# A change to a kernel

A Trainium2 kernel in Tile for eight cores. Each change is traced through the code before it is run; then its result is given, and at the end why.

## The inputs

From the reference program:

~~~python
kernel_name = 'mk_prb_d1_jaxref_r8_add70f'
~~~

The reference program's inputs, by name, type and shape, before any split over the cores:

~~~text
L0_attn_hidden_states: bfloat16 [4, 1024, 128]
L0_attn_W_q: bfloat16 [128, 128]
L0_attn_W_k: bfloat16 [128, 128]
L0_attn_W_v: bfloat16 [128, 128]
L0_attn_W_b: bfloat16 [128, 4]
L0_attn_conv_w_q: bfloat16 [128, 4]
L0_attn_conv_w_k: bfloat16 [128, 4]
L0_attn_conv_w_v: bfloat16 [128, 4]
L0_attn_fir_short_w: bfloat16 [4, 32, 3]
L0_attn_fir_long_w: bfloat16 [4, 32, 31]
L0_attn_W_fuse1: bfloat16 [512, 256]
L0_attn_b_fuse1: bfloat16 [256]
L0_attn_W_fuse2: bfloat16 [256, 16]
L0_attn_b_fuse2: bfloat16 [16]
L0_attn_others_log_tau: bfloat16 [4]
L0_attn_norm_w: bfloat16 [32]
L0_attn_W_o: bfloat16 [128, 128]
L0_ffn_Wgate: bfloat16 [128, 8]
L0_ffn_bgate: bfloat16 [8]
L0_ffn_W1: bfloat16 [8, 128, 256]
L0_ffn_b1: bfloat16 [8, 256]
L0_ffn_W2: bfloat16 [8, 128, 256]
L0_ffn_b2: bfloat16 [8, 256]
L0_ffn_Wg: bfloat16 [8, 256, 256]
L0_ffn_bg: bfloat16 [8, 256]
L0_ffn_Wl: bfloat16 [8, 256, 256]
L0_ffn_bl: bfloat16 [8, 256]
L0_ffn_W3: bfloat16 [8, 256, 128]
L0_ffn_b3: bfloat16 [8, 128]
~~~

## The kernel

This version passes the check below.

~~~python
import numpy as np
import ml_dtypes
import concourse.bass as bass
import concourse.tile as tile
from concourse import mybir
from concourse.libnrt import PhysicalAddress
from concourse.replica_groups import get_dma_mask_from_physical, logical_to_physical_core_id
BF = mybir.dt.bfloat16
F32 = mybir.dt.float32
ALU = mybir.AluOpType
AF = mybir.ActivationFunctionType
AX = mybir.AxisListType
POOL = mybir.EngineType.Pool
X = "L0_attn_hidden_states"
LEVELS = (2, 4, 8, 16, 32)
DIAG = 4096.0
HALO = 64
N = 512
def input_shard_spec():
    return {X: (("core_a", "core_b"), "hbm", None)}
def _consts():
    i = np.arange(128)
    r, c = i[:, None], i[None, :]
    blocks = {}
    blocks["ident"] = (r == c) * 1.0
    low = (r == c + 1) & (c % 2 == 0)
    blocks["m2l"] = low * 1.0 + (r == c) / DIAG
    blocks["m2u"] = low.T * 1.0 + (r == c) / DIAG
    blocks["dneg"] = (r == c) * -DIAG
    for b in LEVELS[:4]:
        same = (r // (2 * b)) == (c // (2 * b))
        blocks["mu%d" % b] = (same & ((r // b) % 2 == 0) & ((c // b) % 2 == 1)) * 1.0
    blocks["mA"] = (c >= r) * 1.0
    hb = (r // 32) == (c // 32)
    blocks["bo"] = hb * 1.0
    blocks["bo32"] = hb / 32.0
    blocks["rep"] = (r % 32 == c % 32) * 1.0
    blocks["ones"] = np.ones((128, 128))
    blocks["zero"] = np.zeros((128, 128))
    names = list(blocks)
    arr = np.concatenate([blocks[n] for n in names], axis=1).astype(ml_dtypes.bfloat16)
    return names, np.ascontiguousarray(arr)
def _route(arm, rank):
    me = int(arm) % 128
    base = arm.logical - arm.logical % 8
    phys = logical_to_physical_core_id(base + rank, arm.node_id_4)
    pa = PhysicalAddress.from_phys(phys, node_id=arm.node_id_4)
    return dict(pid=pa.pnc, routing_id=pa.rid, dma_engine_mask=get_dma_mask_from_physical(me, phys))
def kernel(tc, ins, outs):
    nc = tc.nc
    V, S, G, PE, SP = nc.vector, nc.scalar, nc.gpsimd, nc.tensor, nc.sync
    I = {k[3:]: v for k, v in ins.items()}
    x = ins[X]
    out = outs[0]
    names, arr = _consts()
    NCONST = arr.shape[1]
    cdram = nc.inline_tensor(arr, name="kconsts")
    from contextlib import ExitStack
    es = ExitStack()
    with es:
        cp = es.enter_context(tc.tile_pool(name="cp", bufs=1))
        wp = es.enter_context(tc.tile_pool(name="wp", bufs=2))
        psA = es.enter_context(tc.tile_pool(name="psA", bufs=4, space=bass.MemoryType.PSUM))
        psF = es.enter_context(tc.tile_pool(name="psF", bufs=3, space=bass.MemoryType.PSUM))
        psO = es.enter_context(tc.tile_pool(name="psO", bufs=1, space=bass.MemoryType.PSUM))
        dp = es.enter_context(tc.tile_pool(name="dp", bufs=1, space=bass.MemoryType.DRAM))
        def ct(name, shape, dt=BF):
            return cp.tile(shape, dt, name=name)
        def pa(dt=F32):
            return psA.tile([128, 512], dt, name="pa", tag="pa")
        def py_():
            return pa()[:, 0:256]
        def pf(dt=F32):
            return psF.tile([128, 512], dt, name="pf", tag="pf")
        x_h = ct("x_h", [HALO, 128])
        x_snd = ct("x_snd", [HALO, 128])
        recvS = ct("recvS", [128, 128])
        recv = ct("recv", [128, 8, 512])
        out_sb = ct("out_sb", [128, 4, 128])
        x_tm = ct("x_tm", [128, 4, 128])
        SP.dma_start(out=x_tm[:], in_=x[0].rearrange("(p t) d -> p t d", t=4))
        S.dma_start(out=x_snd[:], in_=x[0, 512 - HALO:512, :])
        ltau = ct("ltau", [128, 4])
        S.dma_start(out=ltau[:], in_=I["attn_others_log_tau"][:].partition_broadcast(128))
        wz = ct("wz", [128, 512])
        V.memset(wz[:].bitcast(F32), 0.0)
        G.memset(x_h[:].bitcast(F32), 0.0)
        G.memset(recvS[:].bitcast(F32), 0.0)
        G.memset(recv[:, 0:3].bitcast(F32), 0.0)
        V.memset(recv[:, 3:8].bitcast(F32), 0.0)
        ccm = es.enter_context(tc.collective(replica_groups=[list(range(8))], shared_outs=[x_h[:], recvS[:], recv[:]], sems=3))
        semH, semS, semO = ccm.sems
        S.preload_act_table_set("natural_log_exp_and_others")
        po = psO.tile([128, 512], F32, name="po", tag="po")
        for i in range(11):
            PE.matmul(po[:], lhsT=wz[:, 0:128], rhs=wz[:], start=True, stop=True)
        epsb = ct("epsb", [128, 4], F32)
        for i, v in enumerate((1e-5, 2e-6, 1e-6, 0.0)):
            V.memset(epsb[:, i:i + 1], v)
        def rsqrt(dst, src, ei, tmp):
            n = src.shape[0]
            S.activation(tmp, src, AF.Ln, bias=epsb[0:n, ei:ei + 1])
            return S.activation(dst, tmp, AF.Exp, scale=-0.5)
        cb = ct("cb", [128, NCONST])
        idt = ct("idt", [128, 128])
        SP.dma_start(out=idt[:], in_=cdram[:, 0:128])
        C = {n: cb[:, i * 128:(i + 1) * 128] for i, n in enumerate(names)}
        ident = idt[:]
        C["ident"] = ident
        wqkv = ct("wqkv", [128, 3, 128])
        cw = ct("cw", [128, 3, 512])
        ld = ((0, "attn_W_q", "attn_conv_w_q"), (1, "attn_W_k", "attn_conv_w_k"), (2, "attn_W_v", "attn_conv_w_v"))
        for i, w, c in (ld[1], ld[0], ld[2]):
            SP.dma_start(out=wqkv[:, i, :], in_=I[w][:, :])
            SP.dma_start(out=cw[:, i, :], in_=I[c][:, :].rearrange("c j -> (c j)").partition_broadcast(128))
            if i == 1:
                SP.dma_start(out=cb[:], in_=cdram[:, :])
        wb = ct("wb", [128, 4])
        SP.dma_start(out=wb[:], in_=I["attn_W_b"][:, :])
        wgate = ct("wgate", [128, 8])
        SP.dma_start(out=wgate[:], in_=I["ffn_Wgate"][:, :])
        bgate = ct("bgate", [128, 8])
        SP.dma_start(out=bgate[:], in_=I["ffn_bgate"][:].partition_broadcast(128))
        fsw = ct("fsw", [128, 3])
        flw = ct("flw", [128, 31])
        SP.dma_start(out=fsw[:], in_=I["attn_fir_short_w"][:, :, :].rearrange("h c j -> (h c) j"))
        SP.dma_start(out=flw[:], in_=I["attn_fir_long_w"][:, :, :].rearrange("h c j -> (h c) j"))
        W1 = ct("W1", [128, 8, 256])
        W2 = ct("W2", [128, 8, 256])
        Wg = ct("Wg", [128, 8, 2, 256])
        Wl = ct("Wl", [128, 8, 2, 256])
        W3 = ct("W3", [128, 8, 2, 128])
        b3 = ct("b3", [8, 128])
        wf1 = ct("wf1", [128, 4, 256])
        wf2 = ct("wf2", [128, 2, 16])
        bf2 = ct("bf2", [128, 16])
        nw = ct("nw", [128, 1])
        wo = ct("wo", [128, 128])
        brow = ct("brow", [66, 128])
        def load_ffn(lo, hi):
            SP.dma_start(out=W1[:, lo:hi], in_=I["ffn_W1"][lo:hi].rearrange("e h f -> h e f"))
            SP.dma_start(out=W2[:, lo:hi], in_=I["ffn_W2"][lo:hi].rearrange("e h f -> h e f"))
            for Wt, n in ((Wg, "Wg"), (Wl, "Wl"), (W3, "W3")):
                SP.dma_start(out=Wt[:, lo:hi].rearrange("h e k f -> h (e k) f"), in_=I["ffn_" + n][lo:hi].rearrange("e (k h) f -> h (e k) f", h=128))
        for i, n in enumerate(("b1", "b2", "bg", "bl")):
            SP.dma_start(out=brow[16 * i:16 * i + 16, :], in_=I["ffn_" + n][:, :].rearrange("e (k f) -> (e k) f", f=128))
        SP.dma_start(out=brow[64:66, :], in_=I["attn_b_fuse1"][:].rearrange("(k f) -> k f", f=128))
        load_ffn(0, 2)
        SP.dma_start(out=wf1[:], in_=I["attn_W_fuse1"][:, :].rearrange("(k p) f -> p k f", p=128))
        SP.dma_start(out=wf2[:], in_=I["attn_W_fuse2"][:, :].rearrange("(k p) f -> p k f", p=128))
        SP.dma_start(out=bf2[:], in_=I["attn_b_fuse2"][:].partition_broadcast(128))
        load_ffn(2, 5)
        for h in range(4):
            SP.dma_start(out=nw[32 * h:32 * h + 32, :], in_=I["attn_norm_w"][:].rearrange("(c o) -> c o", o=1))
        SP.dma_start(out=wo[:], in_=I["attn_W_o"][:, :])
        SP.dma_start(out=b3[:], in_=I["ffn_b3"][:, :])
        load_ffn(5, 8)
        for arm in tc.SwitchCoreId([POOL], n=128):
            rank = arm.logical % 8
            if rank % 2 == 0:
                ccm.remote_dma(x_h[:], x_snd[:], remote_sem=semH, **_route(arm, rank + 1))
            else:
                src = logical_to_physical_core_id(arm.logical - 1, arm.node_id_4)
                ne = bin(get_dma_mask_from_physical(src, int(arm) % 128)).count("1")
                ccm.wait_inc(semH, ne, acquire=[x_h[:]])
        hp = tc.high_priority(offset=1000000)
        hp.__enter__()
        st = ct("st", [128, 5, 6], F32)
        mv = ct("mv", [128, 5, 2], F32)
        rstd = ct("rstd", [128, 5], F32)
        for t in range(4):
            V.bn_stats(st[:, t], x_tm[:, t, :])
            V.bn_aggr(mv[:, t], st[:, t])
        lnv = ct("lnv", [128, 5], F32)
        rsqrt(rstd[:, 0:4], mv[:, 0:4, 1], 0, lnv[:, 0:4])
        xn = ct("xn", [128, 5, 128])
        for t in range(4):
            V.tensor_scalar(xn[:, t], x_tm[:, t, :], mv[:, t, 0:1], rstd[:, t:t + 1], ALU.subtract, ALU.mult)
        wf = ct("wf", [128, 3, 4, 128])
        for i in (1, 0, 2):
            G.tensor_mul(wf[:, i], wqkv[:, i, :].unsqueeze(1).to_broadcast([128, 4, 128]),
                         cw[:, i, :].rearrange("p (c j) -> p j c", j=4))
        xnT = ct("xnT", [128, HALO + N])
        xT = ct("xT", [128, N])
        px = pf(BF)
        for t in range(4):
            PE.transpose(px[:, t * 128:(t + 1) * 128], x_tm[:, t], ident)
        S.copy(xT[:].rearrange("d (p t) -> d t p", t=4), px[:].rearrange("d (t p) -> d t p", t=4))
        pn = pa(BF)
        for t in range(4):
            PE.transpose(pn[:, t * 128:(t + 1) * 128], xn[:, t], ident)
        xd = xnT[:, HALO:].rearrange("d (p t) -> d t p", t=4)
        V.tensor_copy(xd[:, 0:2], pn[:, 0:256].rearrange("d (t p) -> d t p", t=2))
        S.copy(xd[:, 2:4], pn[:, 256:512].rearrange("d (t p) -> d t p", t=2))
        for i in range(2):
            PE.matmul(po[:], lhsT=xn[:, 3], rhs=wz[:], start=True, stop=True)
        hst = V.bn_stats(st[0:HALO, 4], x_h[:])
        V.bn_aggr(mv[0:HALO, 4], st[0:HALO, 4])
        hexp = rsqrt(rstd[0:HALO, 4:5], mv[0:HALO, 4:5, 1], 0, lnv[0:HALO, 4:5])
        itau = ct("itau", [128, 4], F32)
        with tc.issue_after(hexp.ins):
            iexp = S.activation(itau[:], ltau[:], AF.Exp, scale=-1.0)
        with tc.issue_after(iexp.ins):
            spre = S.preload_act_table_set("silu_and_others")
        V.tensor_scalar(xn[0:HALO, 4], x_h[:], mv[0:HALO, 4, 0:1], rstd[0:HALO, 4:5], ALU.subtract, ALU.mult)
        xo = xnT[:, HALO:]
        kT = ct("kT", [128, N])
        qT = ct("qT", [128, N])
        VW = 32 + N + 4
        vT = ct("vT", [128, VW])
        def proj_main(i, mk):
            p = mk()
            for j in (3, 2, 1, 0):
                PE.matmul(p[:, 3 - j:], lhsT=wf[:, i, j], rhs=xnT[:, HALO:HALO - 3 + j + N], start=(j == 3), stop=False, skip_group_check=True)
            return p
        def proj_tail(i, p, dst):
            for j in (2, 1, 0):
                PE.matmul(p[:, 0:3 - j], lhsT=wf[:, i, j], rhs=xnT[:, HALO - 3 + j:HALO], start=False, stop=(j == 0), skip_group_check=True)
            return S.activation(dst, p[:], AF.Silu)
        pk = proj_main(1, pa)
        pq = proj_main(0, pa)
        ph = pa(BF)
        PE.transpose(ph[:, 0:HALO], xn[0:HALO, 4], ident[0:HALO, 0:HALO])
        V.tensor_copy(xnT[:, 0:HALO], ph[:, 0:HALO])
        proj_tail(1, pk, kT[:])
        proj_tail(0, pq, qT[:])
        PE.matmul(po[:], lhsT=C["zero"], rhs=xo, start=True, stop=False, skip_group_check=True)
        def tok(ap, t):
            return ap.rearrange("c (p t) -> c t p", t=4)[:, t, :]
        p = pf()
        for t in range(4):
            PE.matmul(p[:, t * 8:(t + 1) * 8], lhsT=tok(xT[:], t), rhs=wgate[:], start=True, stop=True)
        p2 = pf()
        PE.matmul(p2[:, 0:8], lhsT=C["ones"], rhs=wgate[:], start=True, stop=True)
        csg = ct("csg", [128, 8], F32)
        V.tensor_copy(csg[:], p2[:, 0:8])
        bgf = ct("bgf", [128, 8], F32)
        V.tensor_copy(bgf[:], bgate[:])
        gt = ct("gt", [128, 4, 8], F32)
        V.tensor_mul(gt[:], csg[:].unsqueeze(1).to_broadcast([128, 4, 8]), mv[:, 0:4, 0:1].to_broadcast([128, 4, 8]))
        V.tensor_tensor(gt[:], p[:, 0:32].rearrange("p (t e) -> p t e", t=4), gt[:], ALU.subtract)
        V.tensor_mul(gt[:], gt[:], rstd[:, 0:4].unsqueeze(2).to_broadcast([128, 4, 8]))
        V.tensor_add(gt[:], gt[:], bgf[:].unsqueeze(1).to_broadcast([128, 4, 8]))
        m8 = ct("m8", [128, 4, 8], F32)
        for t in range(4):
            V.max(m8[:, t], gt[:, t])
        dd = ct("dd", [128, 4], F32)
        V.tensor_tensor(dd[:], m8[:, :, 0], m8[:, :, 1], ALU.subtract)
        with tc.issue_after(spre.ins):
            S.activation(dd[:], dd[:], AF.Tanh, scale=0.5)
        w2 = ct("w2", [128, 4], F32)
        V.tensor_scalar(w2[:], dd[:], -0.5, 0.5, ALU.mult, ALU.add)
        g1 = ct("g1", [128, 4, 8], F32)
        g2 = ct("g2", [128, 4, 8], F32)
        V.tensor_tensor(g1[:], gt[:], m8[:, :, 0:1].to_broadcast([128, 4, 8]), ALU.is_ge)
        V.tensor_tensor(g2[:], gt[:], m8[:, :, 1:2].to_broadcast([128, 4, 8]), ALU.is_ge)
        V.tensor_mul(g1[:], g1[:], dd[:].unsqueeze(2).to_broadcast([128, 4, 8]))
        V.tensor_mul(g2[:], g2[:], w2[:].unsqueeze(2).to_broadcast([128, 4, 8]))
        comb = ct("comb", [128, 4, 8])
        V.tensor_add(comb[:], g1[:], g2[:])
        def halves(ap, b, which):
            return ap.rearrange("p t (n two b) -> p t n two b", two=2, b=b)[:, :, :, which, :]
        Uo = ct("Uo", [128, 4, 4, 4, 128])
        Yb = ct("Yb", [128, 5, 4, 4, 128])
        def zero_half(ap, b, which):
            f = ap.rearrange("p h t j -> p (h t) j").bitcast(F32)
            return G.memset(halves(f, b // 2, which), 0.0)
        zer = []
        for li, b in enumerate(LEVELS):
            if li < 4:
                zer.append(zero_half(Uo[:, li], b, 0))
                zer.append(zero_half(Yb[:, li], b, 1))
            else:
                zer.append(G.memset(Yb[:, li].bitcast(F32), 0.0))
        for z in zer:
            tc.add_manual_dep(z.ins, hst.ins.name, mybir.DependencyInfo(mybir.DependencyClass.Sync, mybir.DependencyReason.DATA))
        sqk = ct("sqk", [128, N])
        sqq = ct("sqq", [128, N])
        kp = ct("kp", [128, N])
        qn = ct("qn", [128, N])
        I32 = mybir.dt.int32
        def newton(dst, ms, w, nm):
            ni = ct(nm + "i", [128, w], I32)
            ny = ct(nm + "y", [128, w], I32)
            na = ct(nm + "a", [128, w], F32)
            nb = ct(nm + "b", [128, w], F32)
            V.tensor_single_scalar(ni[:], ms.bitcast(I32), 1, ALU.logical_shift_right)
            V.tensor_scalar(ny[:], ni[:], -1.0, 1597463007.0, ALU.mult, ALU.add)
            yc = ny[:].bitcast(F32)
            for k in range(2):
                V.tensor_mul(na[:], yc, yc)
                V.scalar_tensor_tensor(nb[:], na[:], -0.5, ms, ALU.mult, ALU.mult)
                V.scalar_tensor_tensor(dst if k == 1 else yc, nb[:], 1.5, yc, ALU.add, ALU.mult)
        boc = C["bo"].rearrange("p (h c) -> p h c", c=32)[:, :, 0]
        ms = ct("ms", [128, 48], F32)
        th = ct("thb", [128, 16], F32)
        ib = ct("ib", [128, 16], F32)
        pb = pa()
        for t in range(4):
            PE.matmul(pb[:, 4 * t:4 * t + 4], lhsT=xo[:, 128 * t:128 * t + 128], rhs=wb[:], start=True, stop=True)
        with tc.issue_after(spre.ins):
            S.activation(th[:], pb[:, 0:16], AF.Tanh, scale=0.5)
        V.tensor_scalar(th[:], th[:], 0.5, 0.5, ALU.mult, ALU.add)
        V.tensor_scalar(ms[:, 32:48], th[:], 1e-18, None, ALU.max)
        V.reciprocal(ib[:], ms[:, 32:48])
        V.tensor_mul(sqk[:], kT[:], kT[:])
        V.tensor_mul(sqq[:], qT[:], qT[:])
        V.memset(vT[:, 32 + N:], 0.0)
        pv0 = proj_main(2, pf)
        vsilu = proj_tail(2, pv0, vT[:, 32:32 + N])
        p = pf()
        for j in range(4):
            PE.matmul(p[:, 0:32], lhsT=wf[:, 2, j], rhs=xnT[:, HALO - 35 + j:HALO - 3 + j], start=(j == 0), stop=(j == 3))
        with tc.issue_after(vsilu.ins):
            vsilu = S.activation(vT[:, 0:32], p[:, 0:32], AF.Silu)
        ftap = ct("ftap", [128, 34])
        V.tensor_copy(ftap[:, 0:31], flw[:])
        V.tensor_copy(ftap[:, 31:34], fsw[:])
        wcol = ct("wcol", [128, 4, 9])
        V.memset(wcol[:], 0.0)
        p = pa()
        ftm = ct("ftm", [128, 4, 34])
        V.tensor_mul(ftm[:], ftap[:].unsqueeze(1).to_broadcast([128, 4, 34]),
                     C["bo"].rearrange("p (h c) -> p h c", c=32)[:, :, 0:1].to_broadcast([128, 4, 34]))
        PE.matmul(p[:, 0:136], lhsT=C["rep"], rhs=ftm[:].rearrange("p h j -> p (h j)"), start=True, stop=True)
        pw = p[:, 0:136].rearrange("p (h j) -> p h j", h=4)
        for k in range(4):
            ks = slice(32 * k, 32 * k + 32)
            n = 8 if k < 3 else 7
            V.tensor_copy(wcol[ks, :, 0:n], pw[ks, :, k:k + 4 * n - 3:4])
            if k < 3:
                V.tensor_copy(wcol[ks, :, 8:9], pw[ks, :, 31 + k:32 + k])
        wfir = ct("wfir", [128, 36, 32])
        G.tensor_mul(wfir[:], C["rep"][:, 0:32].unsqueeze(1).to_broadcast([128, 36, 32]),
                     wcol[:].rearrange("p h g -> p (h g)").unsqueeze(2).to_broadcast([128, 36, 32]))
        ptk = pa(BF)
        for t in range(4):
            PE.transpose(ptk[:, t * 128:(t + 1) * 128], kT[:, t * 128:(t + 1) * 128], ident)
        p = pa()
        for t in range(4):
            PE.matmul(p[:, 4 * t:4 * t + 4], lhsT=sqk[:, 128 * t:128 * t + 128], rhs=boc, start=True, stop=True)
        for t in range(4):
            PE.matmul(p[:, 16 + 4 * t:16 + 4 * t + 4], lhsT=sqq[:, 128 * t:128 * t + 128], rhs=boc, start=True, stop=True)
        i2 = names.index("m2l")
        pm = {}
        def dneg(h):
            pm[h] = pa()
            PE.matmul(pm[h][:], lhsT=C["dneg"], rhs=ident.unsqueeze(1).to_broadcast([128, 4, 128]), start=True, stop=False, skip_group_check=True)
        V.scalar_tensor_tensor(ms[:, 0:16], p[:, 0:16], 1e-6, ib[:], ALU.add, ALU.mult)
        V.tensor_scalar(ms[:, 16:32], p[:, 16:32], 1e-6, None, ALU.add)
        rr = ct("rr", [128, 48])
        newton(rr[:], ms[:], 48, "n1")
        dneg(0)
        dneg(1)
        Kt = ct("Kt", [128, 4, 128])
        B = ct("B", [128, 4, 4, 64])
        V.tensor_mul(Kt[:].rearrange("p t (h d) -> p t h d", h=4), ptk[:].rearrange("p (t h d) -> p t h d", t=4, h=4)[:, 0:4],
                     rr[:, 0:16].rearrange("p (t h) -> p t h", h=4).unsqueeze(3).to_broadcast([128, 4, 4, 32]))
        p = pa(BF)
        for t in range(4):
            PE.transpose(p[:, t * 128:(t + 1) * 128], Kt[:, t], ident)
        V.tensor_copy(kp[:, 0:256], p[:, 0:256])
        S.copy(kp[:, 256:512], p[:, 256:512])
        rqx = ct("rqx", [128, 16, 32])
        G.tensor_copy(rqx[:], rr[:, 16:32].unsqueeze(2).to_broadcast([128, 16, 32]))
        G.tensor_copy(B[:, :, :, 32:64], Kt[:].rearrange("p t (h d) -> p t h d", h=4))
        bT = ct("bT", [128, 66], F32)
        p = pf(BF)
        PE.transpose(p[:, 0:66], brow[:], ident[0:66, 0:66])
        V.tensor_copy(bT[:], p[:, 0:66])
        sbt = ct("sbt", [128, 16])
        V.tensor_mul(sbt[:], th[:], rr[:, 32:48])
        TTT = ct("TTT", [128, 4, 1024])
        def Tv(h, w):
            return TTT[:, h, 512 * w:512 * w + 512].rearrange("p (t j) -> p t j", t=4)
        nM = ct("nM", [128, 4, 4, 128])
        AT = ct("AT", [128, 4, 4, 128])
        def bct(ap):
            return ap.unsqueeze(1).to_broadcast([128, 4, ap.shape[-1]])
        def mask_half(ap, b, which):
            m = ap.rearrange("p (n two b) -> p n two b", two=2, b=b)[:, :, which, :]
            return m.unsqueeze(1).to_broadcast([128, 4, 128 // (2 * b), b])
        m2lu = cb[:, i2 * 128:(i2 + 2) * 128]
        for h in range(4):
            hs = slice(32 * h, 32 * h + 32)
            if h not in pm:
                dneg(h)
            p = pm[h]
            for t in range(4):
                ts = slice(128 * t, 128 * t + 128)
                PE.matmul(p[:, ts], lhsT=kp[hs, ts], rhs=kp[hs, ts], start=False, stop=True, skip_group_check=True)
            S.activation(nM[:, h].rearrange("p t j -> p (t j)"), p[:], AF.Copy, scale=-1.0)
            V.tensor_mul(TTT[:, h, 0:1024].rearrange("p (w t j) -> p w t j", w=2, t=4),
                         nM[:, h].unsqueeze(1).to_broadcast([128, 2, 4, 128]),
                         m2lu.rearrange("p (w j) -> p w j", w=2).unsqueeze(2).to_broadcast([128, 2, 4, 128]))
            V.tensor_mul(halves(Uo[:, 0, h], 2, 1), halves(nM[:, h], 2, 1), mask_half(C["mu2"], 2, 1))
        for li, b in enumerate(LEVELS[:4]):
            if li >= 1:
                for h in range(4):
                    G.tensor_mul(halves(Uo[:, li, h], b, 1), halves(nM[:, h], b, 1), mask_half(C["mu%d" % b], b, 1))
        p = pf(BF)
        for t in range(4):
            PE.transpose(p[:, t * 128:(t + 1) * 128], vT[:, 32 + t * 128:32 + (t + 1) * 128], ident)
        V.tensor_mul(B[:, :, :, 0:32], p[:].rearrange("p (t h d) -> p t h d", t=4, h=4)[:, 0:4],
                     sbt[:].rearrange("p (t h) -> p t h", h=4).unsqueeze(3).to_broadcast([128, 4, 4, 32]))
        p = pf()
        for t in range(4):
            PE.matmul(p[:, t * 128:(t + 1) * 128], lhsT=rqx[:, 4 * t:4 * t + 4].rearrange("p h c -> p (h c)"), rhs=ident, start=True, stop=True)
        V.tensor_mul(qn[:], qT[:], p[:])
        combT = ct("combT", [8, N])
        p = pf(BF)
        for t in range(4):
            PE.transpose(p[0:8, t * 128:(t + 1) * 128], comb[:, t], ident)
        V.tensor_copy(combT[:].rearrange("e (p t) -> e t p", t=4), p[0:8, :].rearrange("e (t p) -> e t p", t=4))
        cdr = dp.tile([8, N], BF, name="cdr")
        SP.dma_start(out=cdr[:, :], in_=combT[:])
        cbc = ct("cbc", [128, 8, N])
        SP.dma_start(out=cbc[:], in_=cdr[:, :].partition_broadcast(128))
        hp.__exit__(None, None, None)
        def bias(i, e, f):
            c = 16 * i + 2 * e + f
            return bT[:, c:c + 1]
        zz = {}
        ss = {}
        def pick(late):
            return pa() if late else pf()
        def ffn_x(e, late=False):
            z = wp.tile([128, 2, N], BF, name="z", bufs=3)
            zz[e] = z
            for f in range(2):
                fsl = slice(f * 128, (f + 1) * 128)
                p1 = pick(late)
                PE.matmul(p1[:], lhsT=W1[:, e, fsl], rhs=xo, start=True, stop=True)
                x1 = wp.tile([128, N], BF, name="x1", bufs=3)
                S.activation(x1[:], p1[:], AF.Identity, bias=bias(0, e, f))
                p2 = pick(late)
                PE.matmul(p2[:], lhsT=W2[:, e, fsl], rhs=xo, start=True, stop=True)
                if e < EZ:
                    x2 = wp.tile([128, N], BF, name="x2", bufs=3)
                    S.activation(x2[:], p2[:], AF.Identity, bias=bias(1, e, f))
                    G.tensor_mul(z[:, f], x1[:], x2[:])
                else:
                    V.scalar_tensor_tensor(z[:, f], p2[:], bias(1, e, f), x1[:], ALU.add, ALU.mult)
        def ffn_g(e, after, late=False):
            z = zz[e]
            for f in range(2):
                fsl = slice(f * 128, (f + 1) * 128)
                p1 = pf()
                for k in range(2):
                    PE.matmul(p1[:], lhsT=Wg[:, e, k, fsl], rhs=z[:, k], start=(k == 0), stop=(k == 1))
                sg = wp.tile([128, N], BF, name="sg")
                with tc.issue_after(after.ins):
                    act = S.activation(sg[:], p1[:], AF.Silu, bias=bias(2, e, f))
                sc = wp.tile([128, N], BF, name="sc", bufs=4)
                (V if e == 7 else G).tensor_mul(sc[:], sg[:], cbc[:, e])
                ss[e, f] = sc
            return act
        def ffn_l(e, late=False):
            z = zz[e]
            oo = wp.tile([128, 2, N], BF, name="oo")
            for f in range(2):
                fsl = slice(f * 128, (f + 1) * 128)
                p2 = pick(late)
                for k in range(2):
                    PE.matmul(p2[:], lhsT=Wl[:, e, k, fsl], rhs=z[:, k], start=(k == 0), stop=(k == 1))
                V.scalar_tensor_tensor(oo[:, f], p2[:], bias(3, e, f), ss[e, f][:], ALU.add, ALU.mult)
            for t in range(4):
                for f in range(2):
                    PE.matmul(po[:, t * 128:(t + 1) * 128], lhsT=tok(oo[:, f], t), rhs=W3[:, e, f], start=False, stop=False, skip_group_check=True)
        EA, EB, EZ = 3, 5, 3
        ffn_x(0)
        V4 = ct("V4", [128, 4, VW - 4])
        pe4 = pf()
        for h in range(4):
            hs = slice(32 * h, 32 * h + 32)
            p = pf()
            for k in range(4):
                ks = slice(32 * k, 32 * k + 32)
                PE.matmul(p[ks, :], lhsT=ident[hs, hs], rhs=vT[hs, k:k + 512], start=True, stop=True, tile_position=(32 * h, 32 * k))
            S.copy(V4[:, h, 0:512], p[:])
        for h in range(4):
            for k in range(4):
                ks = slice(32 * k, 32 * k + 32)
                PE.matmul(pe4[ks, 32 * h:32 * h + 32], lhsT=ident[:, 32 * h:32 * h + 32], rhs=vT[:, 512 + k:544 + k], start=True, stop=True, tile_position=(0, 32 * k))
        S.copy(V4[:, :, 512:544], pe4[:, 0:128].rearrange("p (h u) -> p h u", h=4))
        fl = ct("fl", [128, N])
        fs = ct("fs", [128, N])
        for dst, gs in ((fs, (8,)), (fl, tuple(range(8)))):
            p = pf()
            for g in gs:
                u = 30 if g == 8 else 2 + 4 * g
                for h in range(4):
                    PE.matmul(p[32 * h:32 * h + 32, :], lhsT=wfir[:, 9 * h + g], rhs=V4[:, h, u:u + N], start=(g == gs[0]), stop=(g == gs[-1]), tile_position=(0, 32 * h), skip_group_check=True)
            S.copy(dst[:], p[:])
        for t in range(4):
            PE.matmul(po[:, t * 128:(t + 1) * 128], lhsT=tok(combT[:], t), rhs=b3[:], start=False, stop=False, skip_group_check=True)
        for h in range(4):
            hs = slice(32 * h, 32 * h + 32)
            p = pf()
            for t in range(4):
                ts = slice(128 * t, 128 * t + 128)
                PE.matmul(p[:, ts], lhsT=kp[hs, ts], rhs=qn[hs, ts], start=True, stop=True)
            ATr = wp.tile([128, N], BF, name="ATr", bufs=4)
            S.copy(ATr[:], p[:])
            G.tensor_mul(AT[:, h], ATr[:].rearrange("p (t j) -> p t j", t=4), bct(C["mA"]))
        ffn_x(1)
        for e in range(EA):
            last_silu = ffn_g(e, spre)
            ffn_x(e + 2)
            ffn_l(e)
        hp = tc.high_priority(offset=1000000)
        hp.__enter__()
        def two(ap, b, which):
            return ap.rearrange("p (n two b) -> p n two b", two=2, b=b)[:, :, which, :]
        def mg_y(li, h):
            b = LEVELS[li]
            py = py_()
            yv = py.rearrange("p (t n b) -> p t n b", t=4, b=b)
            for t in range(4):
                PE.matmul(yv[:, t], lhsT=Uo[:, li, h, t] if b < 32 else nM[:, h, t], rhs=two(Tv(h, 0)[:, t], b, 0), start=True, stop=True)
            if b < 32:
                S.copy(halves(Yb[:, li, h], b, 0), yv)
            else:
                S.copy(Yb[32:64, li, h, :, 0:32], yv[32:64, :, 0])
                S.copy(Yb[96:128, li, h, :, 64:96], yv[96:128, :, 1])
        def mg_z(li, h):
            b = LEVELS[li]
            last = b == 32
            Y = Yb[:, li, h]
            pz = pa()
            pv = pz[:].rearrange("p (w t n b) -> p w t n b", w=2, t=4, b=b)
            for t in range(4):
                if not last:
                    if h % 2 == 0:
                        PE.matmul(pv[:, 0, t], lhsT=ident, rhs=two(Tv(h, 0)[:, t], b, 0), start=True, stop=False)
                    PE.matmul(pv[:, 0, t], lhsT=Tv(h, 1)[:, t], rhs=two(Y[:, t], b, 0), start=(h % 2 == 1), stop=True)
                PE.matmul(pv[:, 1, t], lhsT=Y[:, t], rhs=two(Tv(h, 1)[:, t], b, 1), start=True, stop=True)
            V.tensor_add(halves(Tv(h, 1), b, 1), halves(Tv(h, 1), b, 1), pv[:, 1])
            if not last:
                if h % 2 == 0:
                    S.copy(halves(Tv(h, 0), b, 0), pv[:, 0])
                else:
                    V.tensor_add(halves(Tv(h, 0), b, 0), halves(Tv(h, 0), b, 0), pv[:, 0])
        units = [(li, h) for li in range(5) for h in range(4)]
        mg_y(*units[0])
        for i in range(len(units)):
            if i + 1 < len(units):
                mg_y(*units[i + 1])
            mg_z(*units[i])
        Ysb = ct("Ysb", [64, 4, 4, 64])
        Ud = ct("Ud", [128, 4, 128])
        Wn = ct("Wn", [128, 4, 128])
        def uw_y(h):
            py = py_()
            pv = py.rearrange("p (t d) -> p t d", t=4)
            for t in range(4):
                PE.matmul(pv[0:64, t], lhsT=Tv(h, 1)[0:64, t, 0:64], rhs=B[0:64, t, h], start=True, stop=True)
            S.copy(Ysb[:, h], pv[0:64])
        def uw_z(h):
            pz = pa()
            zv = pz[:, 0:256].rearrange("p (t d) -> p t d", t=4)
            for t in range(4):
                PE.matmul(zv[64:128, t], lhsT=nM[0:64, h, t, 64:128], rhs=Ysb[:, h, t], start=True, stop=True, tile_position=(0, 64))
            V.tensor_add(B[64:128, :, h], B[64:128, :, h], zv[64:128])
        def uw_u(h):
            hs = slice(32 * h, 32 * h + 32)
            pu = pa()
            uv = pu[:, 0:256].rearrange("p (t d) -> p t d", t=4)
            for t in range(4):
                PE.matmul(uv[:, t], lhsT=Tv(h, 1)[:, t], rhs=B[:, t, h], start=True, stop=True)
            V.tensor_copy(Ud[:, :, hs], uv[:, :, 0:32])
            S.activation(Wn[:, :, hs], uv[:, :, 32:64], AF.Copy, scale=-1.0)
        uw_y(0)
        for h in range(4):
            if h + 1 < 4:
                uw_y(h + 1)
            uw_z(h)
            if h:
                uw_u(h - 1)
        uw_u(3)
        Gt = ct("Gt", [128, 4, 128])
        Nt = ct("Nt", [128, 4, 128])
        p = pa()
        for t in range(4):
            PE.matmul(p[:, t * 128:(t + 1) * 128], lhsT=Wn[:, t], rhs=Kt[:, t], start=True, stop=False)
            PE.matmul(p[:, t * 128:(t + 1) * 128], lhsT=ident, rhs=ident, start=False, stop=True)
        V.tensor_mul(Gt[:], p[:].rearrange("p (t j) -> p t j", t=4), bct(C["bo"]))
        p = pa()
        for t in range(4):
            PE.matmul(p[:, t * 128:(t + 1) * 128], lhsT=Kt[:, t], rhs=Ud[:, t], start=True, stop=True)
        V.tensor_mul(Nt[:], p[:].rearrange("p (t j) -> p t j", t=4), bct(C["bo"]))
        SPt = [None]
        xs = ct("SP1", [128, 256])
        p = pa()
        PE.matmul(p[:, 0:128], lhsT=Gt[:, 0], rhs=ident, start=True, stop=True)
        S.copy(xs[:, 128:256], p[:, 0:128])
        V.tensor_copy(xs[:, 0:128], Nt[:, 0])
        SPt.append(xs)
        for t in range(1, 4):
            w = 256 if t < 3 else 128
            xs2 = ct("SP%d" % (t + 1), [128, 256])
            p = pa()
            PE.matmul(p[:, 0:w], lhsT=Gt[:, t], rhs=SPt[t][:, 0:w], start=True, stop=True)
            V.tensor_add(xs2[:, 0:128], p[:, 0:128], Nt[:, t])
            if t < 3:
                S.copy(xs2[:, 128:256], p[:, 128:256])
            SPt.append(xs2)
        Send = SPt[4][:, 0:128]
        for arm in tc.SwitchCoreId([POOL], n=128):
            rank = arm.logical % 8
            if rank % 2 == 0:
                r = _route(arm, rank + 1)
                ccm.remote_dma(recvS[:], Send, remote_sem=semS, **r)
            else:
                src = logical_to_physical_core_id(arm.logical - 1, arm.node_id_4)
                ne = bin(get_dma_mask_from_physical(src, int(arm) % 128)).count("1")
                ccm.wait_inc(semS, ne, acquire=[recvS[:]])
        qt = ct("qt", [128, N])
        p = pa()
        for t in range(4):
            for h in range(4):
                PE.matmul(p[32 * h:32 * h + 32, t * 128:(t + 1) * 128], lhsT=Wn[:, t, 32 * h:32 * h + 32], rhs=AT[:, h, t], start=True, stop=True, tile_position=(0, 32 * h))
        V.tensor_add(qt[:], qn[:], p[:])
        qp = ct("qp", [128, N])
        V.tensor_copy(qp[:, 0:128], qt[:, 0:128])
        p = pa()
        for t in range(1, 4):
            PE.matmul(p[:, t * 128:(t + 1) * 128], lhsT=SPt[t][:, 128:256], rhs=qt[:, t * 128:(t + 1) * 128], start=True, stop=True)
        S.copy(qp[:, 128:512], p[:, 128:512])
        pd = pa()
        PE.matmul(pd[:], lhsT=C["zero"], rhs=qn[:], start=True, stop=False, skip_group_check=True)
        for t in range(4):
            ts = slice(128 * t, 128 * t + 128)
            for h in range(4):
                PE.matmul(pd[32 * h:32 * h + 32, ts], lhsT=Ud[:, t, 32 * h:32 * h + 32], rhs=AT[:, h, t], start=False, stop=False, tile_position=(0, 32 * h), skip_group_check=True)
            if t:
                PE.matmul(pd[:, ts], lhsT=SPt[t][:, 0:128], rhs=qt[:, ts], start=False, stop=False, skip_group_check=True)
        PE.matmul(pd[:], lhsT=recvS[:], rhs=qp[:], start=False, stop=True, skip_group_check=True)
        dT = ct("dT", [128, N])
        S.activation(dT[:], pd[:], AF.Copy)
        hid = B[:].rearrange("p (f t) h d -> p f (t h d)", f=2)
        for f in range(2):
            p = pa()
            for k, r in enumerate((xo, fs[:], fl[:], dT[:])):
                PE.matmul(p[:], lhsT=wf1[:, k, f * 128:(f + 1) * 128], rhs=r, start=(k == 0), stop=(k == 3))
            with tc.issue_after(last_silu.ins):
                gel = S.activation(hid[:, f], p[:], AF.Gelu, bias=bT[:, 64 + f:65 + f])
        p = pa()
        for t in range(4):
            for f in range(2):
                PE.matmul(p[:, t * 16:(t + 1) * 16], lhsT=hid[:, f, t * 128:(t + 1) * 128], rhs=wf2[:, f], start=(f == 0), stop=(f == 1))
        lg = ct("lg", [128, 4, 4, 4], F32)
        V.tensor_add(lg[:].rearrange("p t h j -> p t (h j)"), p[:, 0:64].rearrange("p (t c) -> p t c", t=4), bct(bf2[:]))
        zt = ct("zt", [128, 16, 4], F32)
        lgv = lg[:].rearrange("p t h j -> p (t h) j")
        V.tensor_mul(zt[:, :, 0:3].rearrange("p (t h) j -> p t h j", t=4), lg[:, :, :, 0:3],
                     itau[:].unsqueeze(1).unsqueeze(3).to_broadcast([128, 4, 4, 3]))
        mx = ct("mx", [128, 16], F32)
        V.tensor_reduce(mx[:], zt[:, :, 0:3], axis=AX.X, op=ALU.max)
        V.tensor_tensor(zt[:, :, 0:3], zt[:, :, 0:3], mx[:].unsqueeze(2).to_broadcast([128, 16, 3]), ALU.subtract)
        V.tensor_copy(zt[:, :, 3:4], lgv[:, :, 3:4])
        th = ct("tg", [128, 16, 4], F32)
        S.activation(th[:], zt[:], AF.Tanh, scale=0.5)
        den = ct("den", [128, 16, 3], F32)
        ex = ct("ex", [128, 16, 3], F32)
        V.tensor_scalar(den[:], th[:, :, 0:3], -1.0, 1.0, ALU.mult, ALU.add)
        V.reciprocal(den[:], den[:])
        V.scalar_tensor_tensor(ex[:], th[:, :, 0:3], 1.0, den[:], ALU.add, ALU.mult)
        sm = ct("sm", [128, 16], F32)
        V.tensor_reduce(sm[:], ex[:], axis=AX.X, op=ALU.add)
        pr = ct("pr", [128, 16], F32)
        V.tensor_scalar(pr[:], th[:, :, 3], 0.5, 0.5, ALU.mult, ALU.add)
        pv_ = ct("pv_", [128, 16], F32)
        V.tensor_scalar(pv_[:], pr[:], 0.09, 0.9, ALU.mult, ALU.add)
        V.tensor_mul(pv_[:], pv_[:], pr[:])
        wgt = ct("wgt", [128, 16], F32)
        V.tensor_scalar(wgt[:], pv_[:], -1.0, 1.0, ALU.mult, ALU.add)
        V.reciprocal(sm[:], sm[:])
        V.tensor_mul(wgt[:], wgt[:], sm[:])
        pp = ct("pp", [128, 16, 4])
        V.tensor_mul(pp[:, :, 0:3], ex[:], wgt[:].unsqueeze(2).to_broadcast([128, 16, 3]))
        V.tensor_copy(pp[:, :, 3], pv_[:])
        ppr = TTT[:, 0:2].rearrange("p a (j t h c) -> p (a j) t h c", j=2, t=4, h=4)
        for j in range(4):
            V.tensor_copy(ppr[:, j].rearrange("p t h c -> p (t h) c"), pp[:, :, j].unsqueeze(2).to_broadcast([128, 16, 32]))
        acc = nM[:].rearrange("p h t j -> p h (t j)")
        for j, src in enumerate((fs[:], fl[:], dT[:], vT[:, 32:32 + N])):
            p = pa()
            for t in range(4):
                PE.matmul(p[:, t * 128:(t + 1) * 128], lhsT=ppr[:, j, t].rearrange("p h c -> p (h c)"), rhs=ident, start=True, stop=True)
            V.tensor_mul(acc[:, j], src, p[:])
        o = ct("o", [128, N])
        V.tensor_add(acc[:, 0], acc[:, 0], acc[:, 1])
        V.tensor_add(acc[:, 2], acc[:, 2], acc[:, 3])
        V.tensor_add(o[:], acc[:, 0], acc[:, 2])
        osq = ct("osq", [128, N])
        V.tensor_mul(osq[:], o[:], o[:])
        p = pa()
        for t in range(4):
            PE.matmul(p[:, 4 * t:4 * t + 4], lhsT=osq[:, t * 128:(t + 1) * 128], rhs=C["bo32"].rearrange("p (h c) -> p h c", c=32)[:, :, 0], start=True, stop=True)
        ms = ct("ms2", [128, 16], F32)
        V.tensor_scalar(ms[:], p[:, 0:16], 1e-5, None, ALU.add)
        rms = ct("rms", [128, 16])
        newton(rms[:], ms[:], 16, "n2")
        rmsr = ct("rmsr", [128, 16, 32])
        V.tensor_copy(rmsr[:], rms[:].unsqueeze(2).to_broadcast([128, 16, 32]))
        orn = pa()
        for t in range(4):
            PE.matmul(orn[:, t * 128:(t + 1) * 128], lhsT=rmsr[:, 4 * t:4 * t + 4].rearrange("p h c -> p (h c)"), rhs=ident, start=True, stop=True)
        on = ct("on", [128, N])
        V.tensor_mul(on[:], o[:], orn[:])
        hp.__exit__(None, None, None)
        nwf = ct("nwf", [128, 1], F32)
        V.tensor_copy(nwf[:], nw[:])
        won = ct("won", [128, 128])
        V.tensor_scalar(won[:], wo[:], nwf[:], None, ALU.mult)
        for e in range(EA, 8):
            ffn_g(e, gel)
            if e + 2 < 8:
                ffn_x(e + 2, e >= EB)
            ffn_l(e, e >= EB)
        for t in range(4):
            PE.matmul(po[:, t * 128:(t + 1) * 128], lhsT=tok(on[:], t), rhs=won[:], start=False, stop=(t == 3), skip_group_check=True)
        V.tensor_add(out_sb[:].rearrange("p t d -> p (t d)"), x_tm[:].rearrange("p t d -> p (t d)"), po[:])
        for arm in tc.SwitchCoreId([POOL], n=128):
            rank = arm.logical % 8
            if rank:
                ccm.remote_dma(recv[:, rank, :], out_sb[:].rearrange("p t d -> p (t d)"), remote_sem=semO, **_route(arm, 0))
            else:
                tot = 0
                for r in range(1, 8):
                    src = logical_to_physical_core_id(arm.logical + r, arm.node_id_4)
                    tot += bin(get_dma_mask_from_physical(src, int(arm) % 128)).count("1")
                ccm.wait_inc(semO, tot, acquire=[recv[:]])
        of = out[:, :, :].rearrange("b s d -> (b s) d").rearrange("(r p t) d -> p r (t d)", r=8, t=4)
        SP.dma_start(out=of[:, 0, :], in_=out_sb[:].rearrange("p t d -> p (t d)"))
        SP.dma_start(out=of[:, 1:8, :], in_=recv[:, 1:8, :])
~~~

## The check

Each version is built for the chip and then run in the instruction-level simulator with its race detector on. The run must end, and the outputs must be finite and agree with the reference within bounds. A version can fail by a data race, a semaphore race, a deadlock, NaN or inf, wrong values, a read of memory that it has not written, or a refusal by the build. The simulator fills memory that was never written with NaN and refuses most reads of bytes that still belong to an earlier tile. Tile gives a tile its slot at its first write; tiles of one tag take their slots in the order in which the code first writes them, while other ready work may be reordered; a deadlock over slots is found when the kernel is built. The race detector takes semaphore waits and drains, with what follows from them, as order. Queue order serves between TensorE's matmuls and transposes, except in the row-tile case below; on another engine it does not order a compute instruction's write after an earlier compute instruction's read, whatever the distance. It also counts as data races, when nothing orders them, two engines on one PSUM bank and 32-partition quadrant, reads included; two matmuls from different row tiles of one tiling mode into one bank and quadrant; and two Pool instructions in which different Q7 cores both read or both write the same 16 partitions, the cores being counted from each operand's start partition. A wait on an engine's compute instruction covers its earlier compute instructions. Most reads of SBUF or PSUM bytes last written under another tensor's name are refused, padding included.

## Change 1, to the kernel above

~~~diff
--- before.py
+++ after.py
@@ -172,7 +172,7 @@
             V.bn_stats(st[:, t], x_tm[:, t, :])
             V.bn_aggr(mv[:, t], st[:, t])
         lnv = ct("lnv", [128, 5], F32)
-        rsqrt(rstd[:, 0:4], mv[:, 0:4, 1], 0, lnv[:, 0:4])
+        lexp = rsqrt(rstd[:, 0:4], mv[:, 0:4, 1], 0, lnv[:, 0:4])
         xn = ct("xn", [128, 5, 128])
         for t in range(4):
             V.tensor_scalar(xn[:, t], x_tm[:, t, :], mv[:, t, 0:1], rstd[:, t:t + 1], ALU.subtract, ALU.mult)
@@ -185,14 +185,15 @@
         px = pf(BF)
         for t in range(4):
             PE.transpose(px[:, t * 128:(t + 1) * 128], x_tm[:, t], ident)
-        S.copy(xT[:].rearrange("d (p t) -> d t p", t=4), px[:].rearrange("d (t p) -> d t p", t=4))
+        with tc.issue_after(lexp.ins):
+            S.copy(xT[:].rearrange("d (p t) -> d t p", t=4), px[:].rearrange("d (t p) -> d t p", t=4))
         pn = pa(BF)
         for t in range(4):
             PE.transpose(pn[:, t * 128:(t + 1) * 128], xn[:, t], ident)
         xd = xnT[:, HALO:].rearrange("d (p t) -> d t p", t=4)
         V.tensor_copy(xd[:, 0:2], pn[:, 0:256].rearrange("d (t p) -> d t p", t=2))
         S.copy(xd[:, 2:4], pn[:, 256:512].rearrange("d (t p) -> d t p", t=2))
-        for i in range(2):
+        for i in range(1):
             PE.matmul(po[:], lhsT=xn[:, 3], rhs=wz[:], start=True, stop=True)
         hst = V.bn_stats(st[0:HALO, 4], x_h[:])
         V.bn_aggr(mv[0:HALO, 4], st[0:HALO, 4])
@@ -218,10 +219,10 @@
                 PE.matmul(p[:, 0:3 - j], lhsT=wf[:, i, j], rhs=xnT[:, HALO - 3 + j:HALO], start=False, stop=(j == 0), skip_group_check=True)
             return S.activation(dst, p[:], AF.Silu)
         pk = proj_main(1, pa)
-        pq = proj_main(0, pa)
         ph = pa(BF)
         PE.transpose(ph[:, 0:HALO], xn[0:HALO, 4], ident[0:HALO, 0:HALO])
         V.tensor_copy(xnT[:, 0:HALO], ph[:, 0:HALO])
+        pq = proj_main(0, pa)
         proj_tail(1, pk, kT[:])
         proj_tail(0, pq, qT[:])
         PE.matmul(po[:], lhsT=C["zero"], rhs=xo, start=True, stop=False, skip_group_check=True)
@@ -341,6 +342,36 @@
             PE.matmul(p[:, 4 * t:4 * t + 4], lhsT=sqk[:, 128 * t:128 * t + 128], rhs=boc, start=True, stop=True)
         for t in range(4):
             PE.matmul(p[:, 16 + 4 * t:16 + 4 * t + 4], lhsT=sqq[:, 128 * t:128 * t + 128], rhs=boc, start=True, stop=True)
+        bT = ct("bT", [128, 66], F32)
+        p = pf(BF)
+        PE.transpose(p[:, 0:66], brow[:], ident[0:66, 0:66])
+        V.tensor_copy(bT[:], p[:, 0:66])
+        hp.__exit__(None, None, None)
+        V4 = ct("V4", [128, 4, VW - 4])
+        pe4 = pf()
+        for h in range(4):
+            hs = slice(32 * h, 32 * h + 32)
+            p = pf()
+            for k in range(4):
+                ks = slice(32 * k, 32 * k + 32)
+                PE.matmul(p[ks, :], lhsT=ident[hs, hs], rhs=vT[hs, k:k + 512], start=True, stop=True, tile_position=(32 * h, 32 * k))
+            S.copy(V4[:, h, 0:512], p[:])
+        for h in range(4):
+            for k in range(4):
+                ks = slice(32 * k, 32 * k + 32)
+                PE.matmul(pe4[ks, 32 * h:32 * h + 32], lhsT=ident[:, 32 * h:32 * h + 32], rhs=vT[:, 512 + k:544 + k], start=True, stop=True, tile_position=(0, 32 * k))
+        S.copy(V4[:, :, 512:544], pe4[:, 0:128].rearrange("p (h u) -> p h u", h=4))
+        fl = ct("fl", [128, N])
+        fs = ct("fs", [128, N])
+        for dst, gs in ((fs, (8,)), (fl, tuple(range(8)))):
+            p = pf()
+            for g in gs:
+                u = 30 if g == 8 else 2 + 4 * g
+                for h in range(4):
+                    PE.matmul(p[32 * h:32 * h + 32, :], lhsT=wfir[:, 9 * h + g], rhs=V4[:, h, u:u + N], start=(g == gs[0]), stop=(g == gs[-1]), tile_position=(0, 32 * h), skip_group_check=True)
+            S.copy(dst[:], p[:])
+        hp = tc.high_priority(offset=1000000)
+        hp.__enter__()
         i2 = names.index("m2l")
         pm = {}
         def dneg(h):
@@ -364,10 +395,6 @@
         rqx = ct("rqx", [128, 16, 32])
         G.tensor_copy(rqx[:], rr[:, 16:32].unsqueeze(2).to_broadcast([128, 16, 32]))
         G.tensor_copy(B[:, :, :, 32:64], Kt[:].rearrange("p t (h d) -> p t h d", h=4))
-        bT = ct("bT", [128, 66], F32)
-        p = pf(BF)
-        PE.transpose(p[:, 0:66], brow[:], ident[0:66, 0:66])
-        V.tensor_copy(bT[:], p[:, 0:66])
         sbt = ct("sbt", [128, 16])
         V.tensor_mul(sbt[:], th[:], rr[:, 32:48])
         TTT = ct("TTT", [128, 4, 1024])
@@ -381,19 +408,21 @@
             m = ap.rearrange("p (n two b) -> p n two b", two=2, b=b)[:, :, which, :]
             return m.unsqueeze(1).to_broadcast([128, 4, 128 // (2 * b), b])
         m2lu = cb[:, i2 * 128:(i2 + 2) * 128]
-        for h in range(4):
-            hs = slice(32 * h, 32 * h + 32)
-            if h not in pm:
-                dneg(h)
-            p = pm[h]
+        for g in range(2):
+            for h in (2 * g, 2 * g + 1):
+                if h not in pm:
+                    dneg(h)
             for t in range(4):
                 ts = slice(128 * t, 128 * t + 128)
-                PE.matmul(p[:, ts], lhsT=kp[hs, ts], rhs=kp[hs, ts], start=False, stop=True, skip_group_check=True)
-            S.activation(nM[:, h].rearrange("p t j -> p (t j)"), p[:], AF.Copy, scale=-1.0)
-            V.tensor_mul(TTT[:, h, 0:1024].rearrange("p (w t j) -> p w t j", w=2, t=4),
-                         nM[:, h].unsqueeze(1).to_broadcast([128, 2, 4, 128]),
-                         m2lu.rearrange("p (w j) -> p w j", w=2).unsqueeze(2).to_broadcast([128, 2, 4, 128]))
-            V.tensor_mul(halves(Uo[:, 0, h], 2, 1), halves(nM[:, h], 2, 1), mask_half(C["mu2"], 2, 1))
+                for h in (2 * g, 2 * g + 1):
+                    hs = slice(32 * h, 32 * h + 32)
+                    PE.matmul(pm[h][:, ts], lhsT=kp[hs, ts], rhs=kp[hs, ts], start=False, stop=True, skip_group_check=True)
+            for h in (2 * g, 2 * g + 1):
+                S.activation(nM[:, h].rearrange("p t j -> p (t j)"), pm[h][:], AF.Copy, scale=-1.0)
+                V.tensor_mul(TTT[:, h, 0:1024].rearrange("p (w t j) -> p w t j", w=2, t=4),
+                             nM[:, h].unsqueeze(1).to_broadcast([128, 2, 4, 128]),
+                             m2lu.rearrange("p (w j) -> p w j", w=2).unsqueeze(2).to_broadcast([128, 2, 4, 128]))
+                V.tensor_mul(halves(Uo[:, 0, h], 2, 1), halves(nM[:, h], 2, 1), mask_half(C["mu2"], 2, 1))
         for li, b in enumerate(LEVELS[:4]):
             if li >= 1:
                 for h in range(4):
@@ -469,29 +498,6 @@
                     PE.matmul(po[:, t * 128:(t + 1) * 128], lhsT=tok(oo[:, f], t), rhs=W3[:, e, f], start=False, stop=False, skip_group_check=True)
         EA, EB, EZ = 3, 5, 3
         ffn_x(0)
-        V4 = ct("V4", [128, 4, VW - 4])
-        pe4 = pf()
-        for h in range(4):
-            hs = slice(32 * h, 32 * h + 32)
-            p = pf()
-            for k in range(4):
-                ks = slice(32 * k, 32 * k + 32)
-                PE.matmul(p[ks, :], lhsT=ident[hs, hs], rhs=vT[hs, k:k + 512], start=True, stop=True, tile_position=(32 * h, 32 * k))
-            S.copy(V4[:, h, 0:512], p[:])
-        for h in range(4):
-            for k in range(4):
-                ks = slice(32 * k, 32 * k + 32)
-                PE.matmul(pe4[ks, 32 * h:32 * h + 32], lhsT=ident[:, 32 * h:32 * h + 32], rhs=vT[:, 512 + k:544 + k], start=True, stop=True, tile_position=(0, 32 * k))
-        S.copy(V4[:, :, 512:544], pe4[:, 0:128].rearrange("p (h u) -> p h u", h=4))
-        fl = ct("fl", [128, N])
-        fs = ct("fs", [128, N])
-        for dst, gs in ((fs, (8,)), (fl, tuple(range(8)))):
-            p = pf()
-            for g in gs:
-                u = 30 if g == 8 else 2 + 4 * g
-                for h in range(4):
-                    PE.matmul(p[32 * h:32 * h + 32, :], lhsT=wfir[:, 9 * h + g], rhs=V4[:, h, u:u + N], start=(g == gs[0]), stop=(g == gs[-1]), tile_position=(0, 32 * h), skip_group_check=True)
-            S.copy(dst[:], p[:])
         for t in range(4):
             PE.matmul(po[:, t * 128:(t + 1) * 128], lhsT=tok(combT[:], t), rhs=b3[:], start=False, stop=False, skip_group_check=True)
         for h in range(4):
~~~

### Trace

1. The diff, hunk by hunk.
 - The local rsqrt result becomes `lexp`.
 - The xT copy on ScalarE is queued after `lexp.ins`.
 - The filler matmul into `po` runs once instead of twice.
 - `pq = proj_main(0, pa)` moves below the halo transpose `ph` and its copy into `xnT[:, 0:HALO]` (tag `pa`, 4 slots).
 - After the norm matmuls a block is inserted: the `bT` transpose, an exit of the priority block, the V4/pe4 packing, the fs/fl FIR (tag `pf`, 3 slots), and a re-entry of high priority.
 - The old `bT` lines and the old V4/FIR block are removed.
 - The nM loop runs in pairs of heads, with the row tiles of h and h+1 alternating.

2. Does `issue_after(lexp.ins)` close a cycle? `lexp` is the Exp that needs `mv[:, 0:4, 1]`, which comes from `x_tm` alone, and `lnv`. Neither needs `xT`. The edge only delays `px`, a `pf` tile. No cycle forms.

3. The single filler matmul has `start=True, stop=True` over the whole of `po`. The real group opens later with `PE.matmul(po[:], lhsT=C["zero"], rhs=xo, start=True, ...)`, so nothing rests on the number of fillers.

4. The `pq` move. Tag `pa` is first written in the order pn, pk, ph, pq. That is four tiles for four slots, and `ph` is freed by the copy to `xnT[:, 0:HALO]`. Does `proj_main` read the halo? For j=3 it reads columns 64 to 575; for j=0 it reads `HALO:HALO-3+N`, 64 to 572, into `p[:, 3:]`. It never goes below column 64. `proj_tail` reads 61 to 63, after the copy. Its `start=True` at j=3 covers all 512 columns, so the tails accumulate onto set bits. This hunk is sound.

5. Producers for the moved block. `brow` is filled by the early DMAs. `vT` is written by the Silu into `32:32+N`, the Silu into `0:32` and the memset of the last 4 columns; the packing reads up to column 547 of VW = 548. `wfir` is written by GpSimd a few lines above from `wcol` and `C["rep"]`. V4 columns 0:512 and 512:544 are both written before the FIR reads `u:u+N`; its furthest read is u=30, ending at 542. All sources exist.

6. `pf` slots and row tiles in that block. First writes run bT's p, then p for h=0 to 3, then pe4, then fs's p, then fl's p. `pe4 = pf()` stands earlier in the text but takes its slot at its first matmul, after the h=3 tile. Each p is drained by ScalarE or VectorE with no need of a later `pf` tile. Row tile 32h writes only its own p, so two row tiles do not share a live bank. The FIR matmuls use full rows and four column tiles. No slot deadlock is visible.

7. Names rebound by the block. The passing lines just above are `p = pa()` followed by eight matmuls, `PE.matmul(p[:, 4 * t:4 * t + 4], lhsT=sqk...` and `PE.matmul(p[:, 16 + 4 * t:...], lhsT=sqq...`. They put sum k² into columns 0:16 and sum q² into 16:32. The reader is `V.scalar_tensor_tensor(ms[:, 0:16], p[:, 0:16], 1e-6, ib[:], ALU.add, ALU.mult)`, with a second read of `p[:, 16:32]`. Before the change nothing assigned `p` in between. Now the inserted block executes `p = pf(BF)`, then `p = pf()` four times, then `p = pf()` for fs and once more for fl. Between `S.copy(dst[:], p[:])` and the reader stand only `i2`, `pm` and the definition of `dneg`, which assigns `pm[h]` and not `p`. So the reader's `p` is the fl accumulator.

8. Could the builder refuse that read or report a race? The fl tile is fp32 [128, 512], fully written, and its release waits for all accessors, so it stays live through the VectorE reads. ScalarE's copy and VectorE's reads of that bank are serialised by Tile. The reader also needs `ib`, which is already computed, so no cycle arises. The read is legal and ordered. The norm tile in `pa` is simply never read.

9. What values follow? `ms[:, 0:16]` becomes (fl[channel, token 0..15] + 1e-6)/beta, and `ms[:, 16:32]` becomes fl at tokens 16..31. These are signed filter outputs with channels on partitions, where positive norms with tokens on partitions were meant.

10. Run `newton` on a negative ms. For -0.1 the bits 0xBDCCCCCD shifted right by one give 0x5EE66666. The constant 1597463007 is 0x5F3759DF, so ny is about 0x0050F379, a subnormal, and rr comes out near zero. For -0.5 the bits 0xBF000000 give 0x5F800000, and ny is -0x48A621, that is 0xFFB759DF, a NaN pattern. The NaN range is roughly -0.93 < ms < -0.233. For -1.0 ny is 0xFF7759DF, about -3.3e38, whose square is inf. With 1/beta near 2, an fl value below about -0.12 suffices in the k columns. The input scales are not printed; with 32 columns, 128 channels and eight cores, values of that size are likely unless the weights are very small.

11. Where does rr go? `Kt` multiplies by `rr[:, 0:16]`, and `kp`, B and nM follow; `rqx` takes `rr[:, 16:32]` into `qn`. A NaN passes through the transposes, and the identity matmuls spread it along the contraction. Even without NaN, small positive ms values give keys far from unit norm, which the triangular inverse by doubling can amplify to inf. At mildest the values are plainly wrong.

12. The paired nM loop. Slots are ptk, norm p, pm0, pm1; then kp's transpose takes a freed slot, and pm2 and pm3 take further freed ones. Row tiles h and h+1 write `pm[h]` and `pm[h+1]`, different banks. `dneg` opens each full bank with `start=True` before the adds. No fault here.

13. The priority blocks: the second `hp` is entered before `i2` and left by the existing exit after `cbc`. They are balanced. `fl`, `fs`, V4 and bT are defined ahead of every later use.

14. Weighing: the rebinding in step 7 is certain on every schedule, and no race or build fault is seen ahead of it. The forecast is failure, most likely as NaN or inf out of `newton` on negative filter outputs, with finite wrong values as the alternative if the inputs are small.

Verdict before the run: it produces NaN or inf (chance of passing: 2 in 100).

### Result

The version produced NaN or inf.

~~~text
concourse.bass_interp.WorkerFailure: Worker process crashed during simulation: 1 (exit code 1), 2 (exit code 1), 3 (exit code 1), 4 (exit code 1), 5 (exit code 1), 6 (exit code 1), 7 (exit code 1), 8 (exit code 1)
Worker 1 raised bass_rust.NonfiniteError: n1y_616 has 600 nan elements, 9.765625%
(The other workers' errors are in this exception's `raised`, and on stderr.)
~~~

## Trying a fix

Step 7 found it, and step 10 gives the NaN: `n1y_616` is `newton`'s `ny` of 128 x 48 words, of which 600 are 9.765625%. The cure must keep the norm tile reachable past the inserted block, so that tile gets its own name.

~~~diff
--- before.py
+++ after.py
@@ -338,9 +338,9 @@
         for t in range(4):
             PE.transpose(ptk[:, t * 128:(t + 1) * 128], kT[:, t * 128:(t + 1) * 128], ident)
-        p = pa()
-        for t in range(4):
-            PE.matmul(p[:, 4 * t:4 * t + 4], lhsT=sqk[:, 128 * t:128 * t + 128], rhs=boc, start=True, stop=True)
-        for t in range(4):
-            PE.matmul(p[:, 16 + 4 * t:16 + 4 * t + 4], lhsT=sqq[:, 128 * t:128 * t + 128], rhs=boc, start=True, stop=True)
+        pnorm = pa()
+        for t in range(4):
+            PE.matmul(pnorm[:, 4 * t:4 * t + 4], lhsT=sqk[:, 128 * t:128 * t + 128], rhs=boc, start=True, stop=True)
+        for t in range(4):
+            PE.matmul(pnorm[:, 16 + 4 * t:16 + 4 * t + 4], lhsT=sqq[:, 128 * t:128 * t + 128], rhs=boc, start=True, stop=True)
         bT = ct("bT", [128, 66], F32)
         p = pf(BF)
@@ -378,6 +378,6 @@
             pm[h] = pa()
             PE.matmul(pm[h][:], lhsT=C["dneg"], rhs=ident.unsqueeze(1).to_broadcast([128, 4, 128]), start=True, stop=False, skip_group_check=True)
-        V.scalar_tensor_tensor(ms[:, 0:16], p[:, 0:16], 1e-6, ib[:], ALU.add, ALU.mult)
-        V.tensor_scalar(ms[:, 16:32], p[:, 16:32], 1e-6, None, ALU.add)
+        V.scalar_tensor_tensor(ms[:, 0:16], pnorm[:, 0:16], 1e-6, ib[:], ALU.add, ALU.mult)
+        V.tensor_scalar(ms[:, 16:32], pnorm[:, 16:32], 1e-6, None, ALU.add)
         rr = ct("rr", [128, 48])
         newton(rr[:], ms[:], 48, "n1")
~~~

Both readers now take the sums of squares, which are nonnegative, so `newton` gets the operands it had in the passing kernel. The norm tile again holds its `pa` slot until VectorE reads it; with `ptk`, `pm[0]` and `pm[1]` that makes four, and the `kp` transpose can wait for `ptk` or the norm tile. The inserted block draws only on `pf`. A race in the reordered blocks, hidden so far, is the remaining risk, and it looks small. Chance of passing: 88 in 100.

The patched version passed the check.

The run confirms that the reads of the wrong tile were the fault: with `pnorm` at the writes and both reads the program passes, and it was not run on a chip. The patch cures it and gives up no part of the change. Naming the moved block's tiles apart would serve as well. The xT ordering, the single filler and the `pq` move passed only together with the rest, so no run proves them alone.

## Why change 1 failed

The deciding rule is Python name binding, and the code shows it: a read of `p` takes the tile bound last, whatever was written before. In the passing kernel the two reads followed the norm matmuls with no assignment to `p` between. On a chip the same instructions would read the filter output in place of the norms, so the result would be wrong there too (not run).

The trace in hindsight. The forecast was right, for the right cause. Step 7 decided it by listing the assignments to `p` between writer and reader. Step 10's bit arithmetic holds on recount as integer arithmetic; VectorE computes in fp32, so the low bits of `ny` differ, which does not change the class of any value named there. That all the NaNs come from step 10's range and none from a later inf is likely, not shown.

Step 5 is false in "reads up to column 547": the last slice is `512 + k:544 + k` with k = 3, so the last column is 546. Step 7 is false in "stand only `i2`, `pm` and the definition of `dneg`": `hp = tc.high_priority(offset=1000000)` and `hp.__enter__()` stand there too, though neither assigns `p`. Neither error touches the finding.

Steps 10 and 14 left the input size open; the NaN elements in the message show that it sufficed. The patched version keeps the moved block and the paired nM loop, so the conclusions of steps 6 and 12 are borne out by the check.

To carry over. When a block is moved between the writes to a tile and its reads, list every name that the block assigns, above all a reused one such as `p`, and check that the later reads still mean the tile that was written for them.
